# A change to a kernel

A Trainium2 kernel in raw Bass. Each change is traced through the code before it is run; then its result is given, and at the end why.

## The inputs

From the reference program:

~~~python
kernel_name = 'mk_conv_preact_d4_conv_nchw48_r2_64373b'
~~~

The reference program's inputs, by name, type and shape:

~~~text
x: float32 [4, 48, 128, 128]
L0_conv_qkv_w: float32 [144, 48, 1, 1]
L0_conv_dw_w: float32 [144, 1, 3, 3]
L0_conv_proj_w: float32 [48, 48, 1, 1]
L0_conv_temperature: float32 [1, 1, 1]
L1_conv_down_w: float32 [48, 48, 5]
L1_conv_down_b: float32 [48]
L1_conv_right_w: float32 [48, 48, 5]
L1_conv_right_b: float32 [48]
L1_conv_left_w: float32 [48, 48, 5]
L1_conv_left_b: float32 [48]
L2_conv_down_w: float32 [48, 48, 5]
L2_conv_down_b: float32 [48]
L2_conv_right_w: float32 [48, 48, 5]
L2_conv_right_b: float32 [48]
L2_conv_left_w: float32 [48, 48, 5]
L2_conv_left_b: float32 [48]
L3_conv_W1: float32 [48, 16]
L3_conv_b1: float32 [16]
L3_conv_gamma: float32 [8]
L3_conv_beta: float32 [8]
L3_conv_dw_w: float32 [8, 1, 3, 3]
L3_conv_dw_b: float32 [8]
L3_conv_pw_w: float32 [8, 8, 1, 1]
L3_conv_pw_b: float32 [8]
L3_conv_W2: float32 [8, 48]
L3_conv_b2: float32 [48]
~~~

## The kernel

This version passes the check below. Parts that the changes do not touch are left out, as marked.

~~~python
import itertools
from contextlib import ExitStack
import concourse.bass as bass
from concourse import mybir
ALU = mybir.AluOpType
ACT = mybir.ActivationFunctionType
AX = mybir.AxisListType.X
F32 = mybir.dt.float32
ds = bass.ds
NB, C, H, W = 4, 48, 128, 128
HALF = 64
P = HALF + C
LO, HI = slice(0, C), slice(HALF, P)
K2, J2 = H // 2, W // 2
SUB = K2 * J2
IMG = 2 * SUB
COLS = NB * IMG
BN = 512
# ... lines 19 to 21 left out
IN_ROWS = 16
IN_COLS = IN_ROWS * W
LOADS = H // IN_ROWS
BLK = 8
NBLK = K2 // BLK
ZSUB = (BLK + 2) * J2
PAIRS = 4 * NBLK
QK = 2 * C
# ... lines 30 to 34 left out
GAP = 6
HELD = 2 * (K2 // 8) - GAP
TOK = 48
# ... lines 38 to 43 left out
WQ = 16
NQ = W // WQ
LN_EPS = 1e-5
TWO = 2
FOUR = 4
# ... lines 49 to 58 stand in the diff
N_BAND = G * 3 * 5
# ... lines 60 to 64 left out
        self.eng, self.sem, self.links, self.turn = eng, sem, 0, None
# ... lines 66 to 70 left out
    def link(self, ins):
        ins.then_inc(self.sem, 1)
        self.links += 1
        self.eng.wait_ge(self.sem, self.links if self.turn is None else self.turn * self.rate + self.links)
def build(nc, x, qkv_t, v_w, dw_t, dw_v, proj_t, temp, scan_w, scan_b,
          w1, b1, gamma, beta, gdw, gdw_b, gpw_t, gpw_b, w2, b2,
          ident_c, group_half_c, group_flat_c, saved, flat, out):
    with ExitStack() as ctx:
        def sb(name, shape):
            return ctx.enter_context(nc.sbuf_tensor(name, shape, F32))
        def sem(name):
            return ctx.enter_context(nc.semaphore(name))
        image = sb("image", [128, COLS])
        identp = sb("identp", [128, 130])
        group_half = sb("group_half", [P, P])
# ... lines 86 to 91 left out
        gn_var = sb("gn_var", [128, NB])
        gn_std = sb("gn_std", [128, NB])
# ... lines 94 to 100 stand in the diff
        ident = identp[:, 1:129]
        one_row = ident[0:P, ONE:ONE + 1]
        image_l = image[0:P, :].rearrange("p (g s k j b) -> p g s k j b", g=2, s=2, k=K2, b=2)
        image_n = image[0:P, :].rearrange("p (g n b) -> p g b n", g=2, b=2)
        def cut(at, dims, parts=128):
            n = 1
            for m in dims:
                n *= m
            v = work[0:parts, at:at + n]
            if len(dims) == 2:
                v = v.rearrange("p (a b) -> p a b", a=dims[0])
# ... lines 112 to 138 stand in the diff
        v_sb, proj_sb, logits, probs, probs_n, mix_t = (cut(at + i * C, [C], C) for i in range(6))
        ones = cut(at + 6 * C, [C])
        at += 7 * C
        dwv_sb, temp_sb, col = cut(at, [9], C), cut(at + 9, [1], C), cut(at + 10, [8], QK)
# ... lines 143 to 155 stand in the diff
        back = kept + [cut(at - 256 - CHUNK, [CHUNK], P)]
        swap_tmp = cut(at - 256, [2, 64, 2], P)
# ... lines 158 to 161 left out
        at = 1024 + G * GW
# ... lines 163 to 169 left out
        at = WORK - KEPT * CHUNK
# ... lines 171 to 185 left out
        bank = [ctx.enter_context(nc.psum_tensor(f"bank{i}", [128, 512], F32)) for i in range(8)]
        bank_gram, bank_small, bank_wt = bank[2], bank[3], bank[4]
        bank_out = bank[5:7]
# ... lines 189 to 191 left out
        s_gate_w = sem("s_gate_w")
# ... lines 193 to 197 left out
        s_zero = sem("s_zero")
        s_border = sem("s_border")
        s_load = [sem(f"s_load{i}") for i in range(FOUR)]
        s_split = sem("s_split")
        s_stat = sem("s_stat")
# ... lines 203 to 206 left out
        s_gn = sem("s_gn")
# ... lines 208 to 213 stand in the diff
        s_square = sem("s_square")
        s_norm_sum = sem("s_norm_sum")
        s_sm_v = sem("s_sm_v")
        s_sm_a = sem("s_sm_a")
        s_sm_t = sem("s_sm_t")
        s_outw = sem("s_outw")
        s_conv = sem("s_conv")
        s_x1 = sem("s_x1")
        s_save = sem("s_save")
        s_raw = [sem(f"s_raw{i}") for i in range(SAVES)]
        s_keep = [sem(f"s_keep{g}") for g in range(2)]
        s_scan_w = sem("s_scan_w")
        s_scan_c = sem("s_scan_c")
# ... lines 227 to 264 left out
        def own_wait(eng, semaphore, value):
            if isinstance(value, int):
                eng.wait_ge(semaphore, value)
                return
            value = eng.compute_val(value)
            eng.wait_ge(s_gap, 2)
            eng.wait_ge(semaphore, value)
# ... lines 272 to 276 left out
        def piece(buf, t):
# ... lines 278 to 281 left out
            return buf.rearrange("p (s n) -> p s n", s=2)
        def summed(t):
# ... lines 284 to 290 stand in the diff
            if t == 0:
# ... lines 292 to 296 left out
        def send_rows(queue, t, parity):
            g, n = t // NBLK, t % NBLK
            for i in range(2):
                queue.dma_start(lines[parity, 2 * g + i, :, n * BLK:(n + 1) * BLK, :],
                                rows_home(t)[(LO, HI)[parity], i, :].rearrange("p (k w) -> p k w", k=BLK))\
                    .then_inc(s_flat[g][i] if n else s_first[g], 16)
# ... lines 303 to 322 stand in the diff
                           (b2_col[LO, :], b2.rearrange("(c o) -> c o", o=1)),
# ... lines 324 to 329 left out
            for c in range(G):
                gate_consts.append((pwr_sb[c * WQ:(c + 1) * WQ, :], gpw_t[c].partition_broadcast(WQ)))
                gate_consts.append((turned_norm[c * WQ:(c + 1) * WQ, 0:1], gamma[c:c + 1].partition_broadcast(WQ)))
# ... lines 333 to 368 stand in the diff
            def bring(t):
                g, n = t // NBLK, t % NBLK
                for half, rows in enumerate((LO, HI)):
                    src = saved[0][half].rearrange("c (g s n) -> c g s n", g=2, s=2)
# ... lines 373 to 439 left out
        def _(pool):
            pool_chain = Chain(pool, s_pool)
            def ms(v, value):
                pool_chain.link(nc.gpsimd.memset(v, value))
# ... lines 444 to 446 left out
            for m in range(2):
# ... lines 448 to 474 stand in the diff
                        continue
                    pool.wait_ge(s_norm_sum, TWO + n)
# ... lines 477 to 540 left out
            for b in range(1, NB):
                pool.wait_ge(s_tok[b], 16)
                pool.wait_ge(s_gn, 7 + b // 2)
                for j in range(3):
                    xn = toks[:, b, j * CHUNK:(j + 1) * CHUNK]
                    nc.gpsimd.tensor_scalar(xn, xn, gn_scale[:, b:b + 1], tok_shift[:, b, j:j + 1],
                                            ALU.mult, ALU.add).then_inc(s_xn, 1)
        @block.scalar
# ... lines 549 to 556 stand in the diff
                act.dma_start(dst, src).then_inc(s_const, 16)
            def split(c):
                m, b, k0 = c % FOUR, c // LOADS, c % LOADS * BLK
                act.wait_ge(s_load[m], 16 * (c // FOUR + 1))
                for q, lanes, dst in ((1, C, HI), (0, HALF, slice(0, HALF))):
                    at = m // 2 * HALF
                    src = in_bufs[m % 2][at:at + lanes, :].rearrange("p (k s j q) -> p s k j q", k=BLK, s=2, j=J2)
                    last = nc.scalar.copy(image_l[dst, b // 2, :, k0:k0 + BLK, :, b % 2], src[:, :, :, :, q])
                last.then_inc(s_split, 1)
            for c in range(LOADS):
                split(c)
            def deviation(r, c0=0, c1=NB, parts=128):
# ... lines 569 to 593 stand in the diff
            def exponentials(b):
                act.wait_ge(s_sm_v, 5 * b + 3)
# ... lines 596 to 648 stand in the diff
                src = summed(t) if layer else piece(image, t).rearrange("p s (n b) -> p b s n", b=2)
                dst = piece(image, t).rearrange("p s (n b) -> p b s n", b=2)
                for i in range(2):
                    b = t // NBLK * 2 + i
# ... lines 653 to 663 stand in the diff
                    return v.rearrange("p g k j b -> p g (k j) b")
                own_wait(act, s_swap, n + 1)
                nc.scalar.copy(swap_tmp[HI], part(LO, 1)).then_inc(s_swap, 1)
                own_wait(act, s_swap, n + 2)
# ... lines 668 to 767 left out
        def _(pe):
            mm = nc.tensor.matmul
            def group_sums(r, parts, groups, c0=0, c1=NB, which=(0, 1)):
                for i in which:
                    pe.wait_ge(s_gn_v, 3 * r + 1 + i)
                    mm(bank_gn[0:parts, i * NB + c0:i * NB + c1], groups, (mean_var[:, :, 0], gn_sq[:, :])[i][0:parts, c0:c1],
                       start=True, stop=True).then_inc(s_gn_mm, 1)
# ... lines 775 to 801 stand in the diff
                def gram_pair(i):
                    pe.wait_ge(s_qk_sb, pairs + (i + 1 + TWO))
                    if i == 0:
                        gram_free()
                    for c in range(2):
                        v = qk_sb[i % 2][:, c * 2 * QK:(c + 1) * 2 * QK]
                        last = mm(bank_gram[0:QK, 0:QK], v[:, 0:QK], v[:, QK:2 * QK], start=(i == 0 and c == 0),
                                  stop=(i == PAIRS - 1 and c == 1))
                    last.then_inc(s_gram, 1)
                for i in range(PAIRS + 1):
                    if i < PAIRS:
                        conv_pair(i)
                    if i:
                        gram_pair(i - 1)
                    if i in slots:
                        slots[i]()
            def norm_sums(b):
                pe.wait_ge(s_sm_v, 5 * b + 1)
                pe.wait_ge(s_norm_sum, TWO + (b + 1) * PAIRS)
                sums = norm_sum[b % 2].rearrange("p (c t s k) -> p c t s k", c=2, t=2, s=2)
                for n, (c, s) in enumerate(itertools.product(range(2), range(2))):
                    mm(bank_small[0:C, 0:C], ones, sums[:, c, 1, s, :], start=(n == 0), stop=(n == 3))
                for n, (c, s) in enumerate(itertools.product(range(2), range(2))):
                    mm(bank_small[0:C, C:C + 1], sums[:, c, 0, s, :], ones[:, 0:1], start=(n == 0), stop=(n == 3))
                for s in range(2):
                    last = mm(bank_small[0:C, 128:128 + C], ident[0:QK, s * C:(s + 1) * C],
# ... lines 828 to 880 stand in the diff
                wt = scan_wt[:, 3 * layer + kind]
                if scan == 0 and at and at % 16 == 0:
                    pe.wait_ge(s_ready, layer * (NBLK - 1) + at // 16)
                for g in range(2):
                    pe.wait_ge(s_state[g], done + (layer * (PASSES * STEPS + 1) + 1))
                    src = line(g, along_w, at)
# ... lines 887 to 1000 left out
        def _(dve):
# ... lines 1002 to 1052 left out
            v.memset(gn_var[:, :], 1.0).then_inc(s_stat, 1)
            dve.wait_ge(s_const, 16 * N_CONST)
            link(v.tensor_scalar(live_row[:, :], one_row, -1.0, 1.0, ALU.mult, ALU.add))
# ... lines 1056 to 1069 stand in the diff
                for s in range(2):
                    at = s * SUB + c % LOADS * BN
                    b = c // LOADS
                    last = take_stats(P, b, c % LOADS * 2 + s, image_n[:, b // 2, b % 2, at:at + BN])
                last.then_inc(s_stat, 1)
            for c in range(LOADS):
                x_stats(c)
# ... lines 1077 to 1084 stand in the diff
                dve.wait_ge(s_gram, pairs + (i + 1))
                v.tensor_copy(qk_sb[i % 2], bank[i % 2][:, 0:4 * QK]).then_inc(s_qk_sb, 1)
                dve.wait_ge(s_norm_sum, pairs + (i + 1))
                dve.wait_ge(s_qk_sb, pairs + (i + 1 + TWO))
                v.tensor_tensor(square[i % 2], qk_sb[i % 2], qk_sb[i % 2], ALU.mult).then_inc(s_square, 1)
            def softmax_step(b, t):
# ... lines 1091 to 1105 left out
                elif t == 3:
                    dve.wait_ge(s_sm_a, 2 * b + 2)
                    link(v.reciprocal(col[0:C, 7:8], col[0:C, 6:7]))
                    v.tensor_scalar(probs_n, probs, col[0:C, 7:8], None, ALU.mult).then_inc(s_sm_v, 1)
                elif t == 4:
                    dve.wait_ge(s_sm_t, 3 * b + 2)
                    v.tensor_copy(mix_t, bank_small[0:C, 64:64 + C]).then_inc(s_sm_v, 1)
# ... lines 1113 to 1132 stand in the diff
                    dve.wait_ge(s_conv, b * 2 * NBLK + 2 * n + (2 * NBLK + sub + 1))
                    if staged is not None:
                        dve.wait_ge(s_stage, staged)
                    dst = image_n[:, b // 2, b % 2, ds(sub * SUB + n * BN, BN)]
                    v.tensor_tensor(dst, dst, bank_out[sub][0:P, :], ALU.add).then_inc(s_x1, 1)
                    dve.wait_ge(s_x1, b * 2 * NBLK + 2 * n + (sub + 1 + TWO))
                    last = take_stats(P, b, 2 * n + sub, dst)
# ... lines 1140 to 1175 stand in the diff
                    softmax_step(NB - 1, t)
                if n >= NBLK - 3:
# ... lines 1178 to 1185 stand in the diff
                _, at = step_at(forward, n)
                src = (at - 1) % H if ahead else at
# ... lines 1188 to 1358 left out
    half = np.concatenate([np.arange(C) // 3, np.full(HALF - C, -1), np.arange(C) // 3])
# ... lines 1360 to 1384 left out
    saved = [nc.dram_tensor(f"saved{i}", (2, C, COLS), F32).ap() for i in range(2)]
    flat = nc.dram_tensor("flat_rows", (NB, C * H * W), F32).ap()
    out = nc.dram_tensor("out_0", (NB, C, H, W), F32, kind="ExternalOutput").ap()
    build(nc, saved=saved, flat=flat, out=out, **aps)
    r = run(nc, [{f"in_{k}": t for k, t in arrays.items()}], core_ids=[0])
    return r.results[0]["out_0"]
~~~

## The check

Each version is built for the chip and then run in the instruction-level simulator with its race detector on. The run must end, and the outputs must be finite and agree with the reference within bounds. A version can fail by a data race, a semaphore race, a deadlock, NaN or inf, wrong values, a read of memory that it has not written, or a refusal by the build. The simulator fills memory that was never written with NaN and refuses most reads of bytes that still belong to an earlier tile.

## Change 1, to the kernel above

~~~diff
--- before.py
+++ after.py
@@ -49,10 +49,13 @@
 ONE = C
 X_STATS = 1 + NB * LOADS
 SLOTS = (0, 2, 5, 8, 11, 14)
-N_CONST = 10
+N_CONST = 15
+BLOCKS = 2 * NB * NBLK
+Z_BUFS = 3
+TAIL = 2 * C // 3
 SAVES = 4
 KEPT = 5
-WORK = 13904
+WORK = 13952
 SLICE = 6
 N_GATE = 7 + 4 * G
 N_SCAN_DMA = 6 * 2 + 6 * 10
@@ -94,7 +97,8 @@
         gn_scale = sb("gn_scale", [128, NB])
         gn_shift = sb("gn_shift", [128, NB])
         live_row = sb("live_row", [P, 1])
-        scan_wt = sb("scan_wt", [P, 6, 3, P])
+        scan_area = sb("scan_area", [128, IN_COLS])
+        scan_wt = scan_area[0:P, 0:18 * P].rearrange("p (t m c) -> p t m c", t=6, m=3)
         band = sb("band", [128, 3 * G, 128])
         gates = sb("gates", [128, 8 * G + 9 * G])
         work = sb("work", [128, WORK])
@@ -112,27 +116,33 @@
             elif len(dims) == 3:
                 v = v.rearrange("p (a b c) -> p a b c", a=dims[0], b=dims[1])
             return v
-        in_bufs = [band[:, :, :].rearrange("p a b -> p (a b)")[:, 0:IN_COLS], cut(WORK - IN_COLS, [IN_COLS])]
-        rows_in = [b[0:P, :] for b in in_bufs]
-        blk_z = [cut(i * 2 * ZSUB, [2 * ZSUB], P) for i in range(2)]
-        blk_n = [cut((2 + i) * 2 * ZSUB, [2 * ZSUB], P) for i in range(2)]
-        blk_2 = [r.rearrange("p (e s n) -> p e s n", e=2, s=2) for r in rows_in]
-        at = 8 * ZSUB
-        qkv_sb = cut(at, [3 * C], P)
+        in_bufs = [band[:, :, :].rearrange("p a b -> p (a b)")[:, 0:IN_COLS], scan_area[:, :]]
+        blk_z = [cut(i * 2 * ZSUB, [2 * ZSUB]) for i in range(Z_BUFS)]
+        at = Z_BUFS * 2 * ZSUB
+        blk_2 = [cut(at + i * 4 * BN, [4 * BN], 96).rearrange("p (e s n) -> p e s n", e=2, s=2) for i in range(2)]
+        at += 8 * BN
+        qkv_sb = cut(at, [3 * C])
         at += 3 * C
-        qk_w = [cut(at + i * 6 * QK, [3, 2 * QK], P) for i in range(2)]
-        qk_w_taps = [w.rearrange("p d (t s c) -> p d t s c", t=2, s=2) for w in qk_w]
-        at += 12 * QK
-        qk_w2 = cut(at, [2, QK], P)
+        qkv_2 = cut(at, [QK], 96)
+        at += QK
+        qk_w = cut(at, [3, 2 * QK])
+        qk_w_taps = qk_w.rearrange("p d (t s c) -> p d t s c", t=2, s=2)
+        at += 6 * QK
+        qk_w2 = cut(at, [2, QK], 96)
         at += 2 * QK
-        v_taps = cut(at, [9, P], C)
-        at += 9 * P
-        out_w = [cut(at + i * 3 * P, [3, P], P) for i in range(2)]
-        at += 6 * P
-        out_w2 = cut(at, [2, C], P)
+        v_taps = cut(at, [9, 128], C)
+        at += 9 * 128
+        v_taps2 = cut(at, [2, 96], C)
+        at += 2 * 96
+        out_w = cut(at, [3, QK])
+        out_w_sides = out_w.rearrange("p d (s c) -> p d s c", s=2)
+        at += 3 * QK
+        out_w2 = cut(at, [2, C], 96)
         at += 2 * C
-        dw_sb = cut(at, [9, 3 * C], P)
-        at += 27 * C
+        dw_sb = cut(at, [9, 3 * C])
+        qk_sb = [cut(at + i * 4 * QK, [4 * QK]) for i in range(2)]
+        square = [cut(at + (2 + i) * 4 * QK, [4 * QK]) for i in range(2)]
+        at += 16 * QK
         gram = cut(at, [QK], QK)
         norms_sq, norms_sb = cut(at + QK, [C + 1], C), cut(at + QK + C + 1, [C + 1], C)
         at += 2 * QK + 2
@@ -143,13 +153,9 @@
         at += 18
         zero_row = cut(at, [J2], P)
         at += J2
-        qk_sb = [cut(at + i * 4 * C * 2, [4 * C * 2]) for i in range(2)]
-        at += 16 * C
-        square = [cut(at + i * 4 * QK, [4 * QK]) for i in range(2)]
-        at += 8 * QK
         band_tail = band[:, :, :].rearrange("p a b -> p (a b)")[:, IN_COLS:]
         norm_sum = [band_tail[:, i * 4 * QK:(i + 1) * 4 * QK] for i in range(2)]
-        assert at <= WORK - IN_COLS, at
+        assert at <= WORK, at
         nat = cut(0, [CHUNK], P)
         at = WORK - KEPT * CHUNK
         kept = [cut(at + i * CHUNK, [CHUNK], P) for i in range(KEPT)]
@@ -208,6 +214,8 @@
         s_wts = sem("s_wts")
         s_stage = sem("s_stage")
         s_pack = sem("s_pack")
+        s_pack_a = sem("s_pack_a")
+        s_fill = [sem(f"s_fill{i}") for i in range(Z_BUFS)]
         s_qk = sem("s_qk")
         s_qk_sb = sem("s_qk_sb")
         s_gram = sem("s_gram")
@@ -284,7 +292,7 @@
             return piece(image if t < HELD else back[t % GAP], t).rearrange("p s (n b) -> p b s n", b=2)
         def unsaved(eng, layer, t):
             if layer == 0:
-                eng.wait_ge(*((s_save, 32) if t < NBLK else (s_raw[t % NBLK // 2], 32)))
+                eng.wait_ge(*((s_save, 16 * 2 * 8) if t < NBLK else (s_raw[t % NBLK // 2], 32)))
             elif t < HELD:
                 eng.wait_ge(s_keep[t // NBLK], 32 * (NBLK, HELD - NBLK)[t // NBLK])
         def rows_home(t):
@@ -303,20 +311,56 @@
         def hidden_views(i):
             return (hid[:, i * 512:(i + 1) * 512].rearrange("p (g t c) -> p t g c", g=4, t=4),
                     bank[2 + i][:, :].rearrange("p (t g c) -> p t g c", t=4, g=4))
-        TAPS = [(LO, 0, 0, 1), (LO, 1, 0, 0), (HI, 0, 0, 2), (HI, 1, 0, 1), (LO, 1, 1, 2), (HI, 0, 1, 0)]
+        def conv_block(b, n):
+            return n if b == 0 else NBLK + (b - 1) * 2 * NBLK + n
+        def out_block(b, n):
+            return 2 * NBLK + b * 2 * NBLK + n if b < NB - 1 else BLOCKS - NBLK + n
+        def block_used(eng, g):
+            phase, n = divmod(g - NBLK, NBLK)
+            if phase % 2 and phase > 0 or phase == 2 * NB - 2:
+                eng.wait_ge(s_conv, 2 * NBLK + phase // 2 * 2 * NBLK + 2 * (n + 1))
+            else:
+                eng.wait_ge(s_qk, 4 + (phase // 2 + 1 if phase >= 0 else 0) * PAIRS + 4 * (n + 1))
+        GAPS = [(slice(C, HALF), slice(HALF + TAIL, P), 1, 0), (slice(P, 128), slice(TAIL, C), 0, 1)]
+        def quarter(m, dy, side):
+            part = (slice(HALF, HALF + TAIL), slice(0, TAIL))[side]
+            if dy == 1:
+                rows = blk_z[m][part, :].rearrange("p (s n) -> p s n", s=2)[:, :, J2:(BLK + 1) * J2]
+            else:
+                at = (dy // 2 + 1) * J2
+                rows = blk_z[m][part, at:at + 2 * (ZSUB - J2)].rearrange("p (s n) -> p s n", s=2)[:, ::-1, 0:BLK * J2]
+            cols = (slice(0, J2 - 1), slice(1, J2))[side]
+            return rows.rearrange("p s (k j) -> p s k j", j=J2)[:, :, :, cols]
+        def packed(m, dy, side):
+            rows = blk_2[m][dy * TAIL:(dy + 1) * TAIL, side].rearrange("p s (k j) -> p s k j", j=J2)
+            return rows[:, :, :, (slice(1, J2), slice(0, J2 - 1))[side]]
+        TAIL_TAPS = [(slice(TAIL, HALF), 0, 0), (slice(HALF + TAIL, 128), 1, 2)]
+        TAPS = [(LO, 0, 1), (LO, 1, 0), (HI, 0, 2), (HI, 1, 1)]
         def conv_rows(sub):
             return [(0, 1, -1), (1, 0, 0), (2, 1, 0)] if sub == 0 else [(0, 0, 0), (1, 1, 0), (2, 0, 1)]
         @block.sync
         def _(sp):
             rows = x.rearrange("b c h w -> b c (h w)")
             sp.wait_ge(s_gap, 2)
-            with sp.Fori(0, NB) as b:
-                with sp.Fori(0, LOADS // FOUR) as q:
-                    for m in range(FOUR):
-                        sp.wait_ge(s_split, b * LOADS + q * FOUR + m + 1)
-                        src = rows[ds(b, 1), :, ds(q * FOUR * IN_COLS + m * IN_COLS, IN_COLS)]
-                        sp.dma_start(in_bufs[m % 2][(LO, HI)[m // 2], :],
-                                     src.rearrange("b c n -> (b c) n")).then_inc(s_load[m], 16)
+            def load(c):
+                m, b, k = c % FOUR, c // LOADS, c % LOADS
+                sp.wait_ge(s_split, c + 1)
+                sp.dma_start(in_bufs[m % 2][m // 2 * HALF:m // 2 * HALF + C, :],
+                             rows[b, :, k * IN_COLS:(k + 1) * IN_COLS]).then_inc(s_load[m], 16)
+            def fill(g):
+                m = g % Z_BUFS
+                sp.wait_ge(s_stage, g + 1)
+                for gap, channels, to, of in GAPS:
+                    dst, src = (blk_z[m][r, J2:J2 + 2 * (BLK + 1) * J2].rearrange("p (k j) -> p k j", j=J2)
+                                for r in (gap, channels))
+                    sp.dma_start(dst[:, :, to:to + J2 - 1], src[:, :, of:of + J2 - 1]).then_inc(s_fill[m], 16)
+            for c in range(3 * FOUR):
+                load(c)
+            for g in range(NBLK):
+                fill(g)
+                if 1 <= g < 6:
+                    for c in range(FOUR * (g + 2), FOUR * (g + 3)):
+                        load(c)
             gate_consts = [(gdw_sb, gdw.partition_broadcast(128)), (gam_sb, gamma.partition_broadcast(128)),
                            (bet_sb, beta.partition_broadcast(128)), (dwb_sb, gdw_b.partition_broadcast(128)),
                            (pwb_sb, gpw_b.partition_broadcast(128)),
@@ -333,36 +377,45 @@
                 gate_consts.append((turned_norm[c * WQ:(c + 1) * WQ, 1:2], beta[c:c + 1].partition_broadcast(WQ)))
                 gate_consts.append((w2r_sb[c * WQ:(c + 1) * WQ, :], w2[c].partition_broadcast(WQ)))
             assert len(gate_consts) == N_GATE
-            for dst, src in gate_consts:
-                sp.dma_start(dst, src).then_inc(s_gate_w, 16)
+            for g in range(NBLK, 2 * NBLK):
+                fill(g)
+                for dst, src in gate_consts[(g - NBLK) * 5:(g - NBLK + 1) * 5]:
+                    sp.dma_start(dst, src).then_inc(s_gate_w, 16)
             sp.wait_ge(s_b2_spread, 16 * 8)
             sp.dma_start(b2_tok[:, :], spread.rearrange("(p j) -> p j", j=3)).then_inc(s_b2_tok, 16)
-            sp.wait_ge(s_scan_w, 1)
-            n_dma = 0
-            for t in range(6):
+            def scan_weights(t):
                 for cols in (LO, HI):
                     sp.dma_start(scan_wt[ONE:ONE + 1, t, 1, cols], scan_b[:, t:t + 1].rearrange("c o -> o c"),
                                  allow_slow_non_contiguous=True).then_inc(s_scan_c, 16)
-                    n_dma += 1
-            for t in range(6):
-                for qi, rows in enumerate((LO, HI)):
+                for qi, part in enumerate((LO, HI)):
                     for qo, cols in enumerate((LO, HI)):
-                        shifts = [m for m in (-1, 0, 1) if 0 <= 2 * m + qi - qo + 2 < 5]
-                        for m in shifts:
-                            sp.dma_start(scan_wt[rows, t, m + 1, cols],
-                                         scan_w[t][:, 2 * m + qi - qo + 2, :]).then_inc(s_scan_c, 16)
-                            n_dma += 1
-            assert n_dma == N_SCAN_DMA
-            sp.wait_ge(s_x1, TWO + 2 * 2 * NBLK)
-            for half, rows in enumerate((LO, HI)):
-                sp.dma_start(saved[0][half, :, 0:2 * IMG], image[rows, 0:2 * IMG]).then_inc(s_save, 16)
-            for i in range(SAVES):
-                sp.wait_ge(s_x1, TWO + (NB - 1) * 2 * NBLK + (i + 1) * 2 * NBLK // SAVES)
-                for half, rows in enumerate((LO, HI)):
-                    dst, src = (v.rearrange("p (s n) -> p s n", s=2)[:, :, i * IMG // SAVES:(i + 1) * IMG // SAVES]
-                                for v in (saved[0][half, :, 2 * IMG:], image[rows, 2 * IMG:]))
-                    sp.dma_start(dst, src).then_inc(s_raw[i], 16)
-            sp.wait_ge(s_save, 32)
+                        for m in (-1, 0, 1):
+                            if 0 <= 2 * m + qi - qo + 2 < 5:
+                                sp.dma_start(scan_wt[part, t, m + 1, cols],
+                                             scan_w[t][:, 2 * m + qi - qo + 2, :]).then_inc(s_scan_c, 16)
+            for g in range(2 * NBLK, 4 * NBLK):
+                fill(g)
+                if 3 * NBLK <= g < 3 * NBLK + 6:
+                    if g == 3 * NBLK:
+                        sp.wait_ge(s_scan_w, 1)
+                    scan_weights(g - 3 * NBLK)
+            halves_in = [image[part, :].rearrange("p (g s n) -> p g s n", g=2, s=2) for part in (LO, HI)]
+            halves_out = [saved[0][half].rearrange("c (g s n) -> c g s n", g=2, s=2) for half in range(2)]
+            def keep(g, cols, signal):
+                for half in range(2):
+                    sp.dma_start(halves_out[half][:, g, :, cols], halves_in[half][:, g, :, cols]).then_inc(signal, 16)
+            for g in range(4 * NBLK, 7 * NBLK):
+                fill(g)
+                if g >= 5 * NBLK and g % 2:
+                    sp.wait_ge(s_x1, TWO + 2 * 2 * NBLK)
+                    i = (g - 5 * NBLK) // 2
+                    keep(0, slice(i * IMG // 8, (i + 1) * IMG // 8), s_save)
+            for g in range(7 * NBLK, BLOCKS):
+                fill(g)
+                for i in {4: (0,), 6: (1,), 7: (2, 3)}.get(g - 7 * NBLK, ()):
+                    sp.wait_ge(s_x1, TWO + (NB - 1) * 2 * NBLK + (i + 1) * 2 * NBLK // SAVES)
+                    keep(1, slice(i * IMG // SAVES, (i + 1) * IMG // SAVES), s_raw[i])
+            sp.wait_ge(s_save, 16 * 2 * 8)
             for i in range(SAVES):
                 sp.wait_ge(s_raw[i], 32)
             sp.wait_ge(s_back_gap, GAP)
@@ -448,27 +501,24 @@
                 nc.gpsimd.memset(in_bufs[m][32:HALF, :], 0.0)
                 nc.gpsimd.memset(in_bufs[m][96:128, :], 0.0).then_inc(s_gap, 1)
             pool.wait_ge(s_gap, 2)
+            ms(qk_w, 0.0)
+            ms(ones, 1.0)
+            nc.gpsimd.memset(out_w, 0.0).then_inc(s_zero, 1)
+            pool.wait_ge(s_zero, 1)
+            ms(zero_row, 0.0)
+            for m in range(Z_BUFS):
+                nc.gpsimd.memset(blk_z[m], 0.0).then_inc(s_border, 1)
             for m in range(2):
-                ms(blk_n[m], 0.0)
-                nc.gpsimd.memset(blk_z[m], 0.0).then_inc(s_border, 1)
-                pool.wait_ge(s_border, m + 1)
-            ms(ones, 1.0)
-            ms(zero_row, 0.0)
-            ms(qk_w[0], 0.0)
-            ms(qk_w[1], 0.0)
-            ms(qk_w2, 0.0)
-            ms(v_taps, 0.0)
-            ms(out_w[0], 0.0)
-            ms(out_w2, 0.0)
-            nc.gpsimd.memset(out_w[1], 0.0).then_inc(s_zero, 1)
-            pool.wait_ge(s_zero, 1)
-            nc.gpsimd.memset(scan_wt[:, :, :, :], 0.0).then_inc(s_scan_w, 1)
-            pool.wait_ge(s_scan_w, 1)
+                nc.gpsimd.memset(blk_2[m], 0.0).then_inc(s_border, 1)
+            pool.wait_ge(s_border, Z_BUFS + 2)
             for b in range(NB):
                 for i in range(PAIRS):
                     n = b * PAIRS + i
                     pool.wait_ge(s_square, n + 1)
                     if i == 0:
+                        if b == 1:
+                            pool.wait_ge(s_split, FOUR + NB * LOADS)
+                            nc.gpsimd.memset(scan_wt, 0.0).then_inc(s_scan_w, 1)
                         if b >= 2:
                             pool.wait_ge(s_sm_t, 3 * (b - 2) + 1)
                         nc.gpsimd.tensor_copy(norm_sum[b % 2], square[i % 2]).then_inc(s_norm_sum, 1)
@@ -549,8 +599,11 @@
         def _(act):
             consts = [(identp[:, :], ident_c), (group_half[:, :], group_half_c),
                       (qkv_sb[LO, :], qkv_t), (qkv_sb[HI, :], qkv_t),
-                      (dw_sb[LO].rearrange("p a b -> p (a b)"), dw_t.partition_broadcast(C)),
-                      (dw_sb[HI].rearrange("p a b -> p (a b)"), dw_t.partition_broadcast(C)),
+                      (qkv_sb[C:HALF, :], qkv_t[TAIL:C, :]), (qkv_sb[P:128, :], qkv_t[TAIL:C, :]),
+                      (qkv_2[0:TAIL, :], qkv_t[0:TAIL, 0:QK]), (qkv_2[TAIL:2 * TAIL, :], qkv_t[0:TAIL, 0:QK]),
+                      (qkv_2[2 * TAIL:3 * TAIL, :], qkv_t[0:TAIL, 0:QK]),
+                      (dw_sb[0:HALF].rearrange("p a b -> p (a b)"), dw_t.partition_broadcast(HALF)),
+                      (dw_sb[HALF:128].rearrange("p a b -> p (a b)"), dw_t.partition_broadcast(HALF)),
                       (v_sb, v_w), (dwv_sb, dw_v), (proj_sb, proj_t), (temp_sb, temp.partition_broadcast(C))]
             assert len(consts) == N_CONST
             for dst, src in consts:
@@ -569,25 +622,28 @@
                 act.wait_ge(s_gn_v, 3 * r + 3)
                 nc.scalar.activation(gn_std[0:parts, c0:c1], gn_var[0:parts, c0:c1], ACT.Sqrt).then_inc(s_gn_std, 1)
             deviation(0, 0, 1)
-            def stage(b, n, m):
+            def stage(g):
+                phase, n = divmod(g - NBLK, NBLK)
+                b = phase // 2 + (phase % 2 == 0) if phase < 2 * NB - 2 else NB - 1
+                b, m = max(b, 0), g % Z_BUFS
                 for sub in range(2):
                     kk0, rows = 1 - sub, BLK + 1
-                    top = isinstance(n, int) and n == 0 and sub == 1
-                    bottom = isinstance(n, int) and n == NBLK - 1 and sub == 0
+                    top, bottom = n == 0 and sub == 1, n == NBLK - 1 and sub == 0
                     if top or bottom:
                         o = sub * ZSUB + (0 if top else BLK + 1) * J2
-                        nc.scalar.copy(blk_z[m][:, o:o + J2], zero_row)
-                        nc.scalar.copy(blk_n[m][:, o:o + J2], zero_row)
+                        nc.scalar.copy(blk_z[m][0:P, o:o + J2], zero_row)
                         rows = BLK
                         kk0 += top
-                    for buf, part, d, e in ((blk_z, slice(0, P), (0, J2), (0, J2)),
-                                            (blk_n, LO, (0, J2 - 1), (1, J2)), (blk_n, HI, (1, J2), (0, J2 - 1))):
-                        dst = buf[m][part, sub * ZSUB + kk0 * J2:sub * ZSUB + (kk0 + rows) * J2]
-                        src = image_l[part, b // 2, sub, ds(n * BLK - 1 + kk0, rows), e[0]:e[1], b % 2]
-                        last = nc.scalar.activation(dst.rearrange("p (k j) -> p k j", j=J2)[:, :, d[0]:d[1]],
-                                                    src, ACT.Identity,
-                                                    bias=gn_shift[part, b:b + 1], scale=gn_scale[part, b:b + 1])
+                    dst = blk_z[m][0:P, sub * ZSUB + kk0 * J2:sub * ZSUB + (kk0 + rows) * J2]
+                    src = image_l[0:P, b // 2, sub, n * BLK - 1 + kk0:n * BLK - 1 + kk0 + rows, :, b % 2]
+                    last = nc.scalar.activation(dst.rearrange("p (k j) -> p k j", j=J2), src, ACT.Identity,
+                                                bias=gn_shift[0:P, b:b + 1], scale=gn_scale[0:P, b:b + 1])
                 last.then_inc(s_stage, 1)
+            def middle_row(g):
+                act.wait_ge(s_stage, g + 1)
+                for side in range(2):
+                    last = nc.scalar.copy(packed(g % 2, 1, side), quarter(g % Z_BUFS, 1, side))
+                last.then_inc(s_pack_a, 1)
             def norms(b):
                 act.wait_ge(s_sm_v, 5 * b + 2)
                 nc.scalar.activation(norms_sb, norms_sq, ACT.Sqrt).then_inc(s_sm_a, 1)
@@ -596,53 +652,34 @@
                 nc.scalar.activation(probs, logits, ACT.Exp, bias=col[0:C, 5:6],
                                      accum_out=col[0:C, 6:7]).then_inc(s_sm_a, 1)
             act.wait_ge(s_gn, 1)
-            act.wait_ge(s_border, 2)
-            for n in range(NBLK):
-                if n >= 2:
-                    act.wait_ge(s_qk, 4 * n)
-                stage(0, n, n % 2)
-                for c in range(4 * n, min(4 * n + 4, (NB - 1) * LOADS)):
-                    split(LOADS + c)
-            deviation(1, 1, NB)
-            act.wait_ge(s_gn, 2)
-            def attention(b, last=False):
-                for n in range(2):
-                    own_wait(act, s_conv, b * 2 * NBLK + (2 * NBLK - 2 + 2 * n))
-                    own_wait(act, s_qk, b * PAIRS + (PAIRS + 4 * n))
-                    stage(b + 1, n, n)
-                norms(b)
-                own_wait(act, s_qk, b * PAIRS + (PAIRS + 8))
-                stage(b + 1, 2, 0)
-                exponentials(b)
-                own_wait(act, s_qk, b * PAIRS + (PAIRS + 12))
-                stage(b + 1, 3, 1)
-                with act.Fori(2, NBLK // 2 - 1) as h:
-                    for u in range(2):
-                        own_wait(act, s_qk, b * PAIRS + 8 * h + (PAIRS + 4 * u))
-                        stage(b + 1, 2 * h + u, u)
-                for n in range(NBLK - 2, NBLK):
-                    own_wait(act, s_qk, b * PAIRS + (PAIRS + 4 * n))
-                    stage(b + 1, n, n % 2)
-                for n in range(2):
-                    own_wait(act, s_qk, b * PAIRS + (2 * PAIRS + 4 * n))
-                    stage(b, n, n)
-                if last:
-                    for n in range(2, NBLK):
-                        own_wait(act, s_conv, b * 2 * NBLK + (2 * NBLK + 2 * n - 2))
-                        stage(b, n, n % 2)
-                        if n in (3, 5):
-                            (norms if n == 3 else exponentials)(b + 1)
-                    return
-                with act.Fori(1, NBLK // 2 - 1) as h:
-                    for u in range(2):
-                        own_wait(act, s_conv, b * 2 * NBLK + 4 * h + (2 * NBLK + 2 * u - 2))
-                        stage(b, 2 * h + u, u)
-                for n in range(NBLK - 2, NBLK):
-                    own_wait(act, s_conv, b * 2 * NBLK + (2 * NBLK + 2 * n - 2))
-                    stage(b, n, n % 2)
-            for b in range(NB - 2):
-                attention(b)
-            attention(NB - 2, True)
+            act.wait_ge(s_border, Z_BUFS + 2)
+            stage(0)
+            middle_row(0)
+            stage(1)
+            middle_row(1)
+            for c in range(LOADS, LOADS + 4):
+                split(c)
+            stage(2)
+            for c in range(LOADS + 4, LOADS + 8):
+                split(c)
+            for g in range(2, BLOCKS):
+                block_used(act, g - 2)
+                middle_row(g)
+                if g == NBLK - 1:
+                    deviation(1, 1, NB)
+                    act.wait_ge(s_gn, 2)
+                if g + 1 < BLOCKS:
+                    stage(g + 1)
+                if g < 6:
+                    for c in range(LOADS + 4 * g, LOADS + 4 * g + 4):
+                        split(c)
+                phase, n = divmod(g - NBLK, NBLK)
+                if phase in (0, 2, 4) and n in (1, 2):
+                    (norms if n == 1 else exponentials)(phase // 2)
+                if phase == 5 and n in (3, 5):
+                    (norms if n == 3 else exponentials)(NB - 1)
+                if g == 7 * NBLK + 1:
+                    deviation(2, 0, 2)
             def normalise(layer, t):
                 act.wait_ge(s_gn, 2 * layer + 3 + t // NBLK)
                 unsaved(act, layer, t)
@@ -653,11 +690,6 @@
                     last = nc.scalar.activation(dst[:, i], src[:, i], ACT.Identity, bias=gn_shift[0:P, b:b + 1],
                                                 scale=gn_scale[0:P, b:b + 1])
                 return last
-            for n in range(NBLK):
-                act.wait_ge(s_conv, NB * 2 * NBLK + 2 * n - 2)
-                stage(NB - 1, n, n % 2)
-                if n == 0:
-                    deviation(2, 0, 2)
             def exchange(along_w, i, n):
                 def part(rows, s):
                     v = image_l[rows, :, s, :, ds(i, 1), :] if along_w else image_l[rows, :, s, ds(i, 1), :, :]
@@ -775,27 +807,25 @@
             pe.wait_ge(s_const, 16 * N_CONST)
             group_sums(0, P, group_half[:, :], 0, 1)
             pe.wait_ge(s_wts, 1)
-            def query_keys(stages, pairs, slots, gram_free, packed):
+            def query_keys(b, slots, gram_free):
+                pairs = b * PAIRS
                 def conv_pair(i):
                     n, sub, kp = i // 4, (i // 2) % 2, 2 * (i % 2)
+                    g = conv_block(b, n)
                     if i % 4 == 0:
-                        pe.wait_ge(s_stage, stages + (n + 1))
-                        if packed is not None:
-                            pe.wait_ge(s_pack, packed + (2 * n + 2))
+                        pe.wait_ge(s_fill[g % Z_BUFS], 32 * (g // Z_BUFS + 1))
+                        pe.wait_ge(s_pack_a, g + 1)
+                        pe.wait_ge(s_pack, 2 * g + 2)
                     pe.wait_ge(s_qk_sb, pairs + (i + 1))
                     for c in range(2):
                         dst = bank[i % 2][:, c * 2 * QK:(c + 1) * 2 * QK]
-                        prods = [(buf, dy, s, dk) for buf in range(2) for dy, s, dk in conv_rows(sub)
-                                 if packed is None or buf == 0 or dy == 2]
-                        for t, (buf, dy, s, dk) in enumerate(prods):
+                        for dy, s, dk in conv_rows(sub):
                             o = s * ZSUB + (1 + 2 * (kp + c) + dk) * J2
-                            last = mm(dst, (blk_z, blk_n)[buf][n % 2][:, o:o + 2 * J2],
-                                      qk_w[buf][:, dy],
-                                      start=(t == 0), stop=(packed is None and t == len(prods) - 1))
-                        for side in range(0 if packed is None else 2):
+                            mm(dst, blk_z[g % Z_BUFS][:, o:o + 2 * J2], qk_w[:, dy], start=(dy == 0), stop=False)
+                        for side in range(2):
                             o = (kp + c) * 2 * J2
                             last = mm(dst.rearrange("p (t s c) -> p t s c", t=2, s=2)[:, :, side, :],
-                                      blk_2[n % 2][:, side, sub, o:o + 2 * J2],
+                                      blk_2[g % 2][:, side, sub, o:o + 2 * J2],
                                       qk_w2[:, side, :].rearrange("p (t c) -> p t c", t=2),
                                       start=False, stop=(side == 1))
                     last.then_inc(s_qk, 1)
@@ -828,53 +858,53 @@
                               gram[:, s * C:(s + 1) * C], start=(s == 0), stop=(s == 1))
                 last.then_inc(s_sm_t, 1)
             def mixing(b):
-                own_wait(pe, s_sm_v, 5 * b + 4)
+                pe.wait_ge(s_sm_v, 5 * b + 4)
                 mm(bank_small[0:C, 64:64 + C], probs_n, proj_sb, start=True, stop=True).then_inc(s_sm_t, 1)
             def tap_weights(b):
                 if not isinstance(b, int) or b == 0:
                     pe.wait_ge(s_wts, 2)
                 pe.wait_ge(s_sm_v, 5 * b + 5)
                 for t in range(9):
-                    last = mm(bank_wt[0:P, t * C:(t + 1) * C], v_taps[:, t, :], mix_t, start=True, stop=True)
+                    mm(bank_wt[:, t * C:(t + 1) * C], v_taps[:, t, :], mix_t, start=True, stop=True)
+                for side in range(2):
+                    last = mm(bank_small[0:96, 256 + side * C:256 + (side + 1) * C], v_taps2[:, side, :], mix_t,
+                              start=True, stop=True)
                 last.then_inc(s_sm_t, 1)
-            def output_conv(b, stages, packed, behind={}):
+            def output_conv(b, behind={}):
                 pe.wait_ge(s_outw, b + 1)
                 for n in range(NBLK):
-                    pe.wait_ge(s_stage, stages + (n + 1))
-                    pe.wait_ge(s_pack, packed + (2 * n + 2))
+                    g = out_block(b, n)
+                    pe.wait_ge(s_fill[g % Z_BUFS], 32 * (g // Z_BUFS + 1))
+                    pe.wait_ge(s_pack_a, g + 1)
+                    pe.wait_ge(s_pack, 2 * g + 2)
                     for sub in range(2):
                         pe.wait_ge(s_x1, b * 2 * NBLK + (2 * n + sub + 1))
-                        prods = []
                         for dy, s, dk in conv_rows(sub):
                             o = s * ZSUB + (1 + dk) * J2
                             for side, cols in enumerate((LO, HI)):
-                                prods.append((cols, out_w[0][:, dy, cols], blk_z[n % 2][:, o:o + BLK * J2]))
+                                mm(bank_out[sub][cols, :], out_w_sides[:, dy, side, :],
+                                   blk_z[g % Z_BUFS][:, o:o + BLK * J2], start=(dy == 0), stop=False)
                         for side, cols in enumerate((LO, HI)):
-                            prods.append((cols, out_w2[:, side, :], blk_2[n % 2][:, side, sub, :]))
-                        for side, cols in enumerate((LO, HI)):
-                            prods.append((cols, out_w[1][:, 2, cols], blk_n[n % 2][:, o:o + BLK * J2]))
-                        for t, (cols, weights, data) in enumerate(prods):
-                            last = mm(bank_out[sub][cols, :], weights, data, start=(t < 2), stop=(t >= len(prods) - 2))
+                            last = mm(bank_out[sub][cols, :], out_w2[:, side, :], blk_2[g % 2][:, side, sub, :],
+                                      start=False, stop=True)
                         last.then_inc(s_conv, 1)
                         if (n, sub) in behind:
                             behind[n, sub]()
-            query_keys(0, 0, {PAIRS - 2: lambda: group_sums(1, P, group_half[:, :], 1, NB)}, lambda: None, None)
+            query_keys(0, {PAIRS - 2: lambda: group_sums(1, P, group_half[:, :], 1, NB)}, lambda: None)
             def next_query_keys(b):
-                query_keys(b * 2 * NBLK + NBLK, b * PAIRS + PAIRS,
-                           {SLOTS[1] - 1: lambda: norm_sums(b), SLOTS[4] - 1: lambda: mixing(b),
-                            SLOTS[5] - 1: lambda: tap_weights(b)},
-                           lambda: pe.wait_ge(s_sm_v, 5 * b + 1),
-                           b * 4 * NBLK)
+                query_keys(b + 1, {SLOTS[1] - 1: lambda: norm_sums(b), SLOTS[4] - 1: lambda: mixing(b),
+                                   SLOTS[5] - 1: lambda: tap_weights(b)},
+                           lambda: pe.wait_ge(s_sm_v, 5 * b + 1))
             for b in range(NB - 2):
                 next_query_keys(b)
-                output_conv(b, b * 2 * NBLK + 2 * NBLK, b * 4 * NBLK + 2 * NBLK)
+                output_conv(b)
             next_query_keys(NB - 2)
-            output_conv(NB - 2, (2 * NB - 2) * NBLK, (NB - 2) * 4 * NBLK + 2 * NBLK,
+            output_conv(NB - 2,
                         {(1, 0): lambda: norm_sums(NB - 1), (5, 0): lambda: mixing(NB - 1),
                          (6, 0): lambda: tap_weights(NB - 1),
                          (6, 1): lambda: group_sums(2, P, group_half[:, :], 0, 2, (0,)),
                          (7, 1): lambda: group_sums(2, P, group_half[:, :], 0, 2, (1,))})
-            output_conv(NB - 1, (2 * NB - 1) * NBLK, (NB - 1) * 4 * NBLK)
+            output_conv(NB - 1)
             def step(layer, done, scan, n):
                 forward, along_w, kind, _ = SCANS[scan]
                 at, _ = step_at(forward, n)
@@ -1056,14 +1086,19 @@
             v.tensor_copy(group_tok[:, :].rearrange("p (g n) -> p g n", n=8),
                           group_half[:, 0:C].rearrange("p (g n) -> p g n", n=3)[:, :, 0:1].to_broadcast([P, 16, 8]))
             dve.wait_ge(s_zero, 1)
-            for rows, pos, buf, dx in TAPS:
+            for taps in (TAIL_TAPS, TAPS):
+                for part, side, dx in taps:
+                    for dy in range(3):
+                        last = v.tensor_tensor(qk_w_taps[part, dy, :, side, :],
+                                               qkv_sb[part, 0:QK].rearrange("p (t c) -> p t c", t=2),
+                                               dw_sb[part, dy * 3 + dx, 0:QK].rearrange("p (t c) -> p t c", t=2),
+                                               ALU.mult)
+                link(last)
+            for side in range(2):
                 for dy in range(3):
-                    v.tensor_tensor(qk_w_taps[buf][rows, dy, :, pos, :],
-                                    qkv_sb[rows, 0:QK].rearrange("p (t c) -> p t c", t=2),
-                                    dw_sb[rows, dy * 3 + dx, 0:QK].rearrange("p (t c) -> p t c", t=2), ALU.mult)
-            for side, dx in ((0, 0), (1, 2)):
-                for dy, rows in enumerate((LO, HI)):
-                    last = v.tensor_tensor(qk_w2[rows, side, :], qkv_sb[rows, 0:QK], dw_sb[rows, dy * 3 + dx, 0:QK], ALU.mult)
+                    part = slice(dy * TAIL, (dy + 1) * TAIL)
+                    last = v.tensor_tensor(qk_w2[part, side, :], qkv_2[part, :], dw_sb[part, dy * 3 + 2 * side, 0:QK],
+                                           ALU.mult)
             last.then_inc(s_wts, 1)
             def x_stats(c):
                 dve.wait_ge(s_split, c + 1 + FOUR)
@@ -1077,8 +1112,14 @@
             dve.wait_ge(s_stat, 1 + LOADS)
             group_norm(0, P, NSTAT, 0, 1)
             for t in range(9):
-                for cols in (LO, HI):
-                    last = v.tensor_scalar(v_taps[:, t, cols], v_sb, dwv_sb[:, t:t + 1], None, ALU.mult)
+                for cols, channels in ((LO, LO), (slice(C, HALF), slice(TAIL, C)), (HI, LO),
+                                       (slice(P, 128), slice(TAIL, C))):
+                    v.tensor_scalar(v_taps[:, t, cols], v_sb[:, channels], dwv_sb[:, t:t + 1], None, ALU.mult)
+            for side in range(2):
+                for dy in range(3):
+                    t = dy * 3 + 2 * side
+                    last = v.tensor_scalar(v_taps2[:, side, dy * TAIL:(dy + 1) * TAIL], v_sb[:, 0:TAIL],
+                                           dwv_sb[:, t:t + 1], None, ALU.mult)
             last.then_inc(s_wts, 1)
             def take_pair(pairs, i):
                 dve.wait_ge(s_qk, pairs + (i + 1 + 4))
@@ -1113,20 +1154,18 @@
                 else:
                     dve.wait_ge(s_sm_t, 3 * b + 3)
                     taps = bank_wt[:, 0:9 * C].rearrange("p (y x c) -> p y x c", y=3, x=3)
-                    for rows, pos, buf, dx in TAPS:
-                        v.tensor_copy(out_w[buf][rows, :, (LO, HI)[pos]], taps[rows, :, dx, :])
-                    for side, dx in ((0, 0), (1, 2)):
-                        for dy, rows in enumerate((LO, HI)):
-                            last = v.tensor_copy(out_w2[rows, side, :], taps[rows, dy, dx, :])
-                    last.then_inc(s_outw, 1)
-            def pack(stages, n, sides=(0, 1)):
-                dve.wait_ge(s_stage, stages + (n + 1))
+                    for part, side, dx in TAIL_TAPS:
+                        last = v.tensor_copy(out_w_sides[part, :, side, :], taps[part, :, dx, :])
+                    link(last)
+                    for part, side, dx in TAPS:
+                        v.tensor_copy(out_w_sides[part, :, side, :], taps[part, :, dx, :])
+                    v.tensor_copy(out_w2, bank_small[0:96, 256:256 + 2 * C].rearrange("p (s c) -> p s c", s=2))\
+                        .then_inc(s_outw, 1)
+            def pack(g, sides=(0, 1)):
+                dve.wait_ge(s_stage, g + 1)
                 for side in sides:
-                    src = (HI, LO)[side]
-                    rows = blk_n[n % 2][src, :].rearrange("p (s n) -> p s n", s=2)
-                    v.tensor_copy(blk_2[n % 2][HI, side], rows[:, :, J2:(BLK + 1) * J2])
-                    v.tensor_copy(blk_2[n % 2][LO, side, 0], rows[:, 1, 0:BLK * J2])
-                    last = v.tensor_copy(blk_2[n % 2][LO, side, 1], rows[:, 0, J2:(BLK + 1) * J2])
+                    for dy in (0, 2):
+                        last = v.tensor_copy(packed(g % 2, dy, side), quarter(g % Z_BUFS, dy, side))
                     last.then_inc(s_pack, 1)
             def add_block(b, n, staged, between=None):
                 for sub in range(2):
@@ -1140,36 +1179,39 @@
                     if between and sub == 0:
                         between()
                 return last
+            pack(0)
             for i in range(PAIRS):
                 take_pair(0, i)
                 if 1 <= i <= (NB - 1) * LOADS:
                     x_stats(LOADS + i - 1)
+                if i % 4 in (1, 2) and i // 4 < NBLK - 1:
+                    pack(i // 4 + 1, (i % 4 - 1,))
                 if i == PAIRS - 3:
                     dve.wait_ge(s_stat, X_STATS)
                     group_norm(1, P, NSTAT, 1, NB)
-            pack(NBLK, 0)
+            pack(conv_block(1, 0))
             def take_all(b):
                 for i in range(PAIRS):
                     take_pair(b * PAIRS + PAIRS, i)
                     if i % 4 in (1, 2) and i // 4 < NBLK - 1:
-                        pack(b * 2 * NBLK + NBLK, i // 4 + 1, (i % 4 - 1,))
+                        pack(conv_block(b + 1, i // 4 + 1), (i % 4 - 1,))
                     if i == PAIRS - 3:
-                        pack(b * 2 * NBLK + 2 * NBLK, 0)
+                        pack(out_block(b, 0))
                     if i in SLOTS:
                         softmax_step(b, SLOTS.index(i))
             for b in range(NB - 2):
                 take_all(b)
                 for n in range(NBLK - 1):
-                    pack(b * 2 * NBLK + 2 * NBLK, n + 1)
-                    add_block(b, n, b * 2 * NBLK + n + (2 * NBLK + 2))
-                add_block(b, NBLK - 1, None, lambda: pack(b * 2 * NBLK + 3 * NBLK, 0)).then_inc(s_stat, 1)
+                    pack(out_block(b, n + 1))
+                    add_block(b, n, out_block(b, n + 1) + 1)
+                add_block(b, NBLK - 1, None, lambda: pack(conv_block(b + 2, 0))).then_inc(s_stat, 1)
             take_all(NB - 2)
             dve.wait_ge(s_stat, X_STATS + 2)
             for n in range(NBLK):
                 if n < NBLK - 1:
-                    pack((2 * NB - 2) * NBLK, n + 1)
-                last = add_block(NB - 2, n, (2 * NB - 2) * NBLK + n + 2 if n < NBLK - 1 else None,
-                                 (lambda: pack((2 * NB - 1) * NBLK, 0)) if n == NBLK - 1 else None)
+                    pack(out_block(NB - 2, n + 1))
+                last = add_block(NB - 2, n, out_block(NB - 2, n + 1) + 1 if n < NBLK - 1 else None,
+                                 (lambda: pack(out_block(NB - 1, 0))) if n == NBLK - 1 else None)
                 if n == NBLK - 1:
                     last.then_inc(s_stat, 1)
                 for t in {0: (0,), 1: (1,), 3: (2,), 4: (3,), 5: (4,), 7: (5,)}.get(n, ()):
@@ -1178,8 +1220,8 @@
                     group_norm(2, P, NSTAT, 0, 2, (n - NBLK + 3,))
             for n in range(NBLK):
                 if n < NBLK - 1:
-                    pack((2 * NB - 1) * NBLK, n + 1)
-                last = add_block(NB - 1, n, (2 * NB - 1) * NBLK + n + 2 if n < NBLK - 1 else None)
+                    pack(out_block(NB - 1, n + 1))
+                last = add_block(NB - 1, n, out_block(NB - 1, n + 1) + 1 if n < NBLK - 1 else None)
             last.then_inc(s_stat, 1)
             def step(layer, done, scan, n):
                 forward, along_w, kind, ahead = SCANS[scan]
~~~

### Trace

1. Hunks in order.
 - Constants: `N_CONST` 15, `BLOCKS` 64, `Z_BUFS` 3, `TAIL` 32, `WORK` 13952.
 - `scan_wt` becomes a view of `scan_area`, which also serves as `in_bufs[1]`.
 - Work layout: three `blk_z` of 128 lanes, `blk_n` gone, `blk_2` on 96 lanes, single `qk_w` and `out_w`, `qk_sb`/`square` laid over `dw_sb`.
 - New semaphores `s_pack_a`, `s_fill[3]`; the `s_save` total becomes 256.
 - Helpers `conv_block`, `out_block`, `block_used`, `quarter`, `packed`.
 - Sync: unrolled loads, `fill`, gate constants, scan weights and saves interleaved.
 - Pool: memsets reordered, `scan_wt` memset moved to b=1.
 - Scalar: more constants, `stage(g)`, `middle_row`, one loop over 64 blocks.
 - Tensor: K=128 products plus packed products; `bank_small[0:96,256:352]` is new.
 - Vector: weights, `v_taps2`, `out_w2`, `pack(g)` numbering.

2. Space. 3840+4096=7936; +144+96+576+192=8944; +1152+192=10288; +288+96=10672; +1536=12208; then 194+336+18+64 gives 12820, below 13952. Tile growth is 192 B for `work` and 128 B for `scan_area`. Some small tensors are left out, so the full SBUF total cannot be formed; growth is 320 B.

3. Is the aliasing of `dw_sb` ordered? Its last readers are the Vector products before `last.then_inc(s_wts, 1)`. The first `qk_sb` copy waits `s_qk`, whose first new increment follows `pe.wait_ge(s_wts, 1)`. That closes it. The constants list counts 2+2+2+2+1+2+4=15.

4. Are the taps right? Lanes 48..63 get odd-column channels 32..47 with `to`=1, `of`=0, so position j holds column 2j-1: side 0, dx 0, as `TAIL_TAPS` says. Lanes 112..127 hold column 2j+2: side 1, dx 2. `TAIL_TAPS` covers 32..63 and 96..127; `link(last)` then precedes the `TAPS` overwrite of 0..47 and 64..111. Start partitions are 0, 32, 64, 96, and the two inputs of each product share a start quadrant.

5. `quarter` rows. For dy=0, `at`=64 and the two halves start at 64 and 640; reversed, sub 0 reads row 10 and sub 1 row 1, matching `conv_rows`. For dy=2, `at`=128 gives rows 11 and 2, ending at 1280 exactly. `packed` never writes its padding column, which the Pool memset zeroed. The reversed slice gives an ordinary negative step; what the builder does with it is not printed.

6. Does `fill` cover what is read? It copies rows 1..18 of 20; products read rows 1..9 of half 0 and 10..18 of half 1. Edge rows zeroed by `blk_z[m][0:P, o:o + J2]` are carried by the fill. The fill leaves column 0 of lanes 48..63 alone, yet `stage` writes those lanes from `image_l[0:P...]`. `split` fills these image lanes from input lanes that Pool memset to zero, so the value there is `gn_shift`. If lane 48's shift were 1 (the ones row, see `one_row`/`live_row`), padding would be wrong. The body of `group_norm` is left out, so this stays a risk rather than a finding.

7. Slot reuse in `blk_z`. `stage(g + 1)` follows `block_used(act, g - 2)`, the previous owner of that slot. Tensor reads block g-2 only after `s_fill`, `s_pack_a` and `s_pack`, so fill, middle-row and pack reads are finished too. Each `s_fill` gains 32 per block and the next fill on it cannot start before the old block is consumed, so the counts cannot mix.

8. `block_used` values. g=0: phase -1, `s_qk` 8, which is pairs 0..3 over the initial 4. g=8: 4+32+4=40. g=16: phase 1, `s_conv` 18 over the initial 16. g=56: phase 6, 16+48+2=66. `stage` image numbers for phases -1..6 are 0,1,0,2,1,3,2,3, in agreement with `conv_block` and `out_block`.

9. `blk_2` has two slots. Vector packs block n+1 at pair 4n+1, after taking a pair later than block n-1. In the output loop it packs n+1 after `add_block(n-1)` waited on `s_conv`. The `between` pack follows sub 0 of block 7, after all of block 6. Lanes 32..63 from Scalar are guarded by `block_used`.

10. Startup deadlock? Sync issues loads 0..11; load 11 needs split 7, done before `stage(0)`. Loads 12..15 follow fill 1 and need split 11, done before `stage(2)`. Loads 28..31 follow fill 5 and need split 27, done at g=4. Vector's `x_stats` 28 comes at i=21; Scalar's g=5 needs only pair 15. No cycle. At i=29 `group_norm(1)` needs Tensor slot 30 and `deviation(1)` at g=7; block 7 is already staged and its middle row done.

11. Softmax. `norms(0)` at g=9 waits for Vector's i=2, which needs stages 8 and 9, both issued. `exponentials(0)` at g=10 waits for i=5, which needs `pack` of block 10; `stage(10)` ran at g=9. For the last image, norms at g=51 and exponentials at g=53 serve Vector steps at n=3 and n=4; the required stages 52 and 53 precede them. `deviation(2, 0, 2)` at g=57 waits on conv 55, which Vector's tail does not hold back.

12. Sync's later waits. `scan_wt` memset waits `s_split` 36: all 32 splits over the initial 4, so the aliased input is dead. There are 12+60 scan DMAs. Saves run at odd g from 41 to 55, eight times two times 16 = 256. The `s_x1` wait at g=41 needs only blocks up to 40. At g=60, 62, 63 the awaited adds need stages already passed. The wait on `s_b2_spread` now precedes fill 16; its producer is left out. If it followed Pool's norm loop it would deadlock, but nothing printed places it there.

13. PSUM. `tap_weights` writes `bank_small` after `s_sm_v` 5b+5, when `mix_t` has been copied, so its start clears no open group; the PSUM page of the Trainium skill says a start clears the whole bank on the written quadrants. Vector's `out_w2` copy waits `s_sm_t` 3b+3. Output sides write lanes 0..47 and 64..111, which are different quadrants. `out_w` is rewritten only after the previous convolution was waited on.

14. Residual add. `add_block` n waits for the stage of block n+1, which reads its halo row first. The last block needs none.

15. Weighing: no fault is established in printed lines. The riskiest access is the fill into lanes also written by `stage`; slot order closes with `pe.wait_ge(s_fill[...])` and `block_used`. Open points are lane 48's shift and the `s_b2_spread` producer. The forecast is a pass with moderate confidence.

Verdict before the run: it passes the check (chance of passing: 66 in 100).

### Result

The version passed the check. It also gave the right result on a Trainium2 chip.

## Why change 1 passed

A near version deadlocked:

~~~text
DeadlockException: Deadlock detected!
simulate(): machine quiescent with 9 timeline(s) still parked — deadlock:
  Core 0: ACT waits for PE, PE waits for DVE, DVE waits for ACT.
  The program has branches, so an instruction said to be still to come may never run.
  Core 0: ACT is stuck at I-1969 (EventSemaphore, just before kernel.py:645): s_conv (Sem136) is 66 and must be >= 68. PE I-5217 (Matmult, kernel.py:888) would add 1, but comes 8 instructions after I-5209, where PE is stuck; 13 more instructions would add to it.
[cut]
~~~

From that version to this one:

~~~diff
--- before.py
+++ after.py
@@ -679,5 +679,5 @@
                 if phase == 5 and n in (3, 5):
                     (norms if n == 3 else exponentials)(NB - 1)
-                if g == BLOCKS - 1:
+                if g == 7 * NBLK + 1:
                     deviation(2, 0, 2)
             def normalise(layer, t):
~~~

ACT, PE and DVE meet in a ring around the last image, and the place of `deviation(2, 0, 2)` decides whether it closes. DVE runs the third `group_norm(2, P, NSTAT, 0, 2, ...)` part at n = 7 of image NB - 2, and only afterwards calls `pack(out_block(NB - 1, 1))`, block 57. That part likely waits for the Sqrt of `deviation`; its body is left out.

`if g == 7 * NBLK + 1:` issues the Sqrt at g = 57. Before it, ACT needs only `block_used(act, 55)`, `s_conv` 16 + 32 + 16 = 64, which PE reaches by ending image NB - 2. The sums for it hang behind (6, 1) and (7, 1) of that convolution, so they need no later block.

The near version issued it at g = 63. ACT first stops at g = 59 in `block_used(act, 57)`: 16 + 48 + 4 = 68, the message's number. The count stands at 66 because block 56 was packed early by the `between` lambda. PE waits for block 57, likely on `s_pack`, 2 * 57 + 2 = 116; DVE waits for ACT. The 1 + 13 increments still to come are the 14 left of 16. The deciding rule comes from the code's in-order waits; the message confirms the ring.

The trace in hindsight. Step 11 reached the right place but only half the reason. It said `deviation(2, 0, 2)` at g=57 "waits on conv 55, which Vector's tail does not hold back". The wait on block 55's convolution is `block_used`, at `s_conv` 64; `deviation` itself waits `s_gn_v` 3 * 2 + 3 = 9. The edge back, from DVE's group norm to the pack of block 57, was not traced, and step 15 named the fill as riskiest instead.

The other counts agree when recounted. Steps 6 and 12 left doubts resting on left-out lines, lane 48's shift and the producer of `s_b2_spread`; the pass settles both for this run in the simulator, and the right result on the chip agrees.

To carry over. When one engine's work is merged into a single block loop, check each side task placed in it both ways: what it waits for, and which other engine must have its result before feeding a block that the loop later waits on.
